# A change to a kernel

A Trainium2 kernel in raw Bass. Each change is traced through the code before it is run; then its result is given, and at the end why.

## The inputs

The reference program's inputs, by name, type and shape:

~~~text
L0_attn_x: float32 [2, 1024, 128]
L0_attn_Wq: float32 [512, 128]
L0_attn_Wk: float32 [512, 128]
L0_attn_Wv: float32 [1024, 128]
L0_attn_Wa: float32 [1024, 128]
L0_attn_ba: float32 [1024]
L0_attn_Wb: float32 [8, 128]
L0_attn_bb: float32 [8]
L0_attn_Wg: float32 [1024, 128]
L0_attn_Wo: float32 [128, 1024]
L0_attn_qc_w: float32 [512, 1, 4]
L0_attn_qc_b: float32 [512]
L0_attn_kc_w: float32 [512, 1, 4]
L0_attn_kc_b: float32 [512]
L0_attn_vc_w: float32 [1024, 1, 4]
L0_attn_vc_b: float32 [1024]
L0_attn_ln_w: float32 [128]
L0_attn_ln_b: float32 [128]
L0_ffn_router_w: float32 [8, 128]
L0_ffn_w1: float32 [128, 1536]
L0_ffn_w2: float32 [1536, 128]
L1_attn_w_kv_down: float32 [128, 128]
L1_attn_w_kv_up: float32 [128, 2048]
L1_attn_w_q: float32 [128, 1024]
L1_attn_w_out: float32 [1024, 128]
L1_ffn_W_router: float32 [128, 8]
L1_ffn_b_router: float32 [8]
L1_ffn_W1: float32 [8, 128, 512]
L1_ffn_b1: float32 [8, 512]
L1_ffn_W2: float32 [8, 512, 128]
L1_ffn_b2: float32 [8, 128]
~~~

## The kernel

This version passes the check below. Parts that the changes do not touch are left out, as marked.

~~~python
from contextlib import ExitStack
import concourse.bass as bass
from concourse import mybir
F32 = mybir.dt.float32
BF16 = mybir.dt.bfloat16
I32, U32 = mybir.dt.int32, mybir.dt.uint32
ALU = mybir.AluOpType
ACT = mybir.ActivationFunctionType
AX = mybir.AxisListType
P = 128
B, T, C = 2, 1024, 128
NT = B * T // P
H, DK, DV, TAPS = 8, 64, 128, 4
G = H * DK // P
TS = 64
NS = T // TS
CH = 16
NC = TS // CH
BK = 4
NB = CH // BK
# ... lines 21 to 34 stand in the diff
    def __init__(self, engine, semaphore):
        self.engine, self.semaphore, self.count = engine, semaphore, 0
    def step(self, instruction):
        self.count += 1
        instruction.then_inc(self.semaphore, 1)
        self.engine.wait_ge(self.semaphore, self.count)
def stage_end(nc, sems):
    numbers = sorted(s.num for s in sems)
    first = [n for n in numbers if n - 1 not in numbers]
    last = [n for n in numbers if n + 1 not in numbers]
    for lo, hi in zip(first, last):
        nc.gpsimd.sem_clear(range(lo, hi + 1))
    nc.all_engine_barrier()
def make_constants(nc, pool, made, cst):
    ch = Chain(pool, made)
    select = nc.gpsimd.affine_select
    for name, value in (("ident", 1.0), ("centre", 1.0 / P - 1.0)):
        fill = 0.0 if name == "ident" else 1.0 / P
        ch.step(nc.gpsimd.memset(cst[name][:, :], value))
        ch.step(select(out=cst[name][:, :], in_=cst[name][:, :], pattern=[[-1, P]], compare_op=ALU.is_equal,
                       fill=fill, base=0, channel_multiplier=1))
    ch.step(nc.gpsimd.memset(cst["eps"][:, :], EPS))
    ch.step(nc.gpsimd.memset(cst["minus_half"][:, :], -0.5))
    ch.step(nc.gpsimd.memset(cst["mean_rows"][:, :], 1.0 / P))
    ch.step(nc.gpsimd.memset(cst["head_sum"][:, :], 0.0))
    for h in range(2):
        ch.step(nc.gpsimd.memset(cst["head_sum"][DK * h:DK * h + DK, h:h + 1], 1.0))
def make_masks(nc, ch, cst):
    select = nc.gpsimd.affine_select
    ch.step(nc.gpsimd.memset(cst["head_masks"][:, :, :], -1.0 / DK))
    for part in range(2):
        for i in range(NB):
            rows = slice(BK * H * i, BK * H * (i + 1))
            v = cst["head_masks"][rows, part, :].rearrange("p (i h s) -> p i h s", i=NB, h=H)
            ch.step(select(out=v, in_=v, pattern=[[0, NB], [-BK, H], [0, BK]], compare_op=ALU.is_ge, fill=0.0,
                           base=0, channel_multiplier=1))
            ch.step(select(out=v, in_=v, pattern=[[0, NB], [BK, H], [0, BK]], compare_op=ALU.is_ge, fill=0.0,
                           base=BK - 1, channel_multiplier=-1))
            if part == 0:
                ch.step(nc.gpsimd.memset(v[:, 0:i + 1], 0.0))
            else:
                if i:
                    ch.step(nc.gpsimd.memset(v[:, 0:i], 0.0))
                ch.step(select(out=v[:, i], in_=v[:, i], pattern=[[BK, H], [1, BK]], compare_op=ALU.is_ge,
                               fill=0.0, base=0, channel_multiplier=-1))
    ch.step(nc.gpsimd.memset(cst["pair_rows"][:, :], -1.0 / DK))
    for i in range(NB):
        v = cst["pair_rows"][BK * H * i:BK * H * (i + 1), :]
        ch.step(select(out=v, in_=v, pattern=[[-2 * BK, G]], compare_op=ALU.is_ge, fill=0.0, base=0,
                       channel_multiplier=1))
        ch.step(select(out=v, in_=v, pattern=[[2 * BK, G]], compare_op=ALU.is_ge, fill=0.0, base=2 * BK - 1,
                       channel_multiplier=-1))
    ch.step(nc.gpsimd.memset(cst["above_diag"][:, :], 0.0))
    ch.step(select(out=cst["above_diag"][:, :], in_=cst["above_diag"][:, :], pattern=[[-1, P]],
                   compare_op=ALU.is_ge, fill=-1e30, base=0, channel_multiplier=1))
    ch.step(nc.gpsimd.memset(cst["lower"][:, :, :], 1.0))
    ch.step(select(out=cst["lower"][:, :, :], in_=cst["lower"][:, :, :], pattern=[[1, NE], [-1, NE]],
                   compare_op=ALU.is_gt, fill=0.0, base=0, channel_multiplier=0))
    ch.step(nc.gpsimd.memset(cst["ident16"][:, :], 1.0))
    ch.step(select(out=cst["ident16"][:, :], in_=cst["ident16"][:, :], pattern=[[-1, P]],
                   compare_op=ALU.is_equal, fill=0.0, base=0, channel_multiplier=1))
def delta_attention(nc, cst, ps, d, res):
    with ExitStack() as ctx:
# ... lines 98 to 104 left out
        N = B * TS
        HALF = 4 * N
# ... lines 107 to 112 left out
        wo = sb("wo", [P, H, C])
# ... lines 114 to 124 left out
        with ExitStack() as once:
            wraw = once.enter_context(nc.sbuf_tensor("wraw", [P, 2 * G * P + H * DV], F32))
            wtap = once.enter_context(nc.sbuf_tensor("wtap", [P, TAPS, 2 * G * P + H * DV], F32))
            with nc.Block() as block:
                @block.sync
                def _(sp):
# ... lines 131 to 142 left out
                    sp.dma_start(wo[:, :, :], d["WoT"]).then_inc(load_wo, 16)
# ... lines 144 to 155 left out
                    nc.vector.memset(kq[:, :, :, :, :, :, :, :, :].rearrange("p f b c q i g h s -> p (f b c q i g h s)"), 0.0)
                    dve.wait_ge(load_x, 16 * 3)
                    for j in range(TAPS):
                        dve.wait_ge(load_tap[j], 16)
                        nc.vector.tensor_tensor(taps[:, j, :], wraw[:, :], wtap[:, j, :], ALU.mult)
                    dve.wait_ge(load_b, 16 * 3)
                    nc.vector.tensor_scalar(bias_a[:, 1, :], bias_a[:, 0, :], 0.5, None, ALU.mult)
                    nc.vector.tensor_scalar(bias_a[:, 2, :], bias_a[:, 0, :], -1.0, None, ALU.mult)
                    nc.vector.tensor_scalar(bias_b[:, 1:2], bias_b[:, 0:1], 0.5, None, ALU.mult)
        qk = sb("qk", [P, 2 * G, B, TS])
        vd = sb("vd", [P, 2, H, B, TS])
        th = sb("th", [P, H, B, TS])
        ex = sb("ex", [P, H, B, TS])
        di = sb("di", [P, 3, HB * NC, CH])
        rr = sb("rr", [P, H, B, TS])
        near = sb("near", [P, G, B, NBLK, 6])
        gn = sb("gn", [P, H, B, NBLK, 6])
        tmp = sb("tmp", [P, HB * NBLK, 2, 2])
        gq = sb("gq", [P, 4, 2, P])
        kt = sb("kt", [P, 2, P])
        kfull = sb("kfull", [P, 4, G, P])
        ends = sb("ends", [HB * NC, DV])
        decay = sb("decay", [P, DS, B, G, DV])
        ends_dram = nc.dram_tensor("ends_dram", (2, HB * NC, DV), F32).ap()
        prod = sb("prod", [P, B, H, BK, BK])
        w = sb("w", [P, B, NB, H, BK])
        wt = sb("wt", [P, B, P])
        o = vd
        gate = sb("gate", [P, H * N])
        cs = sb("cs", [P, H * N])
        sq = sb("sq", [P, H * N])
        NEAR = B * NBLK * 6
        PART = H * N // 4
        var_rows = sb("var_rows", [P, PART])
        rstd = sb("rstd", [P, H])
        rate_rows = sb("rate_rows", [H, N])
        rates_dram = nc.dram_tensor("rates_dram", (2, H, N), F32).ap()
        var_dram = nc.dram_tensor("var_dram", (2, 4, PART), F32).ap()
        rstd_dram = nc.dram_tensor("rstd_dram", (2, P, H), F32).ap()
        near_rows = sb("near_rows", [P, NEAR])
        near_dram = nc.dram_tensor("near_dram", (2, P, NEAR), F32).ap()
        names = ("ring_done ring_act ring_dve rates_stored near_stored var_stored var_in rstd_stored rates_in0 rates_in1 near_in0 near_in1 rstd_in near_done copied m_done scaled normed rstd_done gated "
                 "prepared d_done r_made diag_made kt_made k_kept ends_stored masks_made masks_chain")
        S = {n: sem("a_" + n) for n in names.split()}
        two = lambda n: [sem(f"a_{n}{b}") for b in range(B)]
        z_ready, w_ready, wt_ready, wt_kept = two("z_ready"), two("w_ready"), two("wt_ready"), two("wt_kept")
        p_ready, s_ready, s_back, o_ready, o_kept = (two("p_ready"), two("s_ready"), two("s_back"), two("o_ready"),
                                                     two("o_kept"))
        decay_in = [[sem(f"a_decay_in{b}{k}") for k in range(DS)] for b in range(B)]
        dve_chain, pool_chain = sem("a_dve_chain"), sem("a_pool_chain")
        every = list(S.values()) + [dve_chain, pool_chain] + decay_in[0] + decay_in[1]
        for pair in (z_ready, w_ready, wt_ready, wt_kept, p_ready, s_ready, s_back, o_ready, o_kept):
            every += pair
        PRODUCTS = tuple(f"p{j}" for j in range(2 * NC))
        BY_DVE = ("wo",) + PRODUCTS
        BOTH = [["k0.0"], ["k0.1"], ["k1.0"], ["k1.1", "p0"],
                ["q0.0"], ["q0.1"], ["b", "a0"], ["n", "a1", "p1"],
                ["wo.0"], ["wo.1"], ["a2"], ["a3", "p2"],
                ["g0.0"], ["g0.1"], ["c0"], ["p3"],
                ["g1.0"], ["g1.1"], ["c1"], ["p4"],
                ["var", "q1.0"], ["q1.1"], ["v0.0"], ["v0.1", "p5"],
# ... lines 217 to 223 stand in the diff
        def columns(n):
            return PAD + min(max(n, 0), NS - 1) * TS
        def bank(ring, f, item):
            return ps[:, BANKS[(ring.done(f, item) - 1) % len(BANKS)], :]
        def product_of(f, j):
            return NC * f + (j + 1) // 2, 1 - j % 2
        def pe_item(pe, ring, f, nx, name, at_next, at_last):
            item, _, half = name.partition(".")
            r = ring.done(f, item)
            out = bank(ring, f, item)
            if r > len(BANKS) and half != "1":
                vector, count = ring.kept(r - len(BANKS))
                pe.wait_ge(S["ring_dve" if vector else "ring_act"], count)
            kind, j = item[0], item[-1]
            if item == "var":
                vector, count = ring.kept(ring.done(f, "c1"))
                pe.wait_ge(S["ring_act"], count)
                for u in range(4):
                    mm = pe.matmul(out[32 * u:32 * u + 32, 0:PART], lhsT=cst["mean_rows"][:, :],
                                   rhs=sq[:, u * PART:(u + 1) * PART], start=True, stop=True, skip_group_check=True)
            elif kind == "p":
                cc, b = product_of(f, int(j))
                if cc % NC == 0 and cc:
                    pe.wait_ge(S["copied"], 16 * (cc // NC))
                keys = kq[:, cc // NC % 2, b, cc % NC, :, :, :, :, :].rearrange("p q i g h s -> p (q i g h s)")
                pe.matmul(out[:, 0:2 * P], lhsT=keys[:, 0:P], rhs=keys, start=True, stop=True, skip_group_check=True)
                mm = pe.transpose(out[:, 2 * P:3 * P], keys[:, 0:P], cst["ident"][:, :])
            elif item == "wo":
                pe.wait_ge(S["gated"], 2 * f + 2)
                for h in {"0": range(H // 2), "1": range(H // 2, H)}[half]:
                    mm = pe.matmul(out[:, 0:C], lhsT=cs[:, h * N:(h + 1) * N], rhs=wo[:, h, :], start=(h == 0), stop=(h == H - 1))
            elif item == "dt":
                pe.wait_ge(S["d_done"], f + 1)
                mm = pe.transpose(out[0:HB * NC, 0:P], di[:, 2 * nx, :, CH - 1], cst["ident"][:, :])
            elif kind == "g":
                x = xT[:, :, columns(at_last):columns(at_last) + TS]
                for u in {"0": range(2), "1": range(2, 4)}[half]:
                    h = 4 * int(j) + u
                    mm = pe.matmul(out[:, u * N:(u + 1) * N].rearrange("p (b t) -> p b t", b=B), lhsT=wg[:, h * P:(h + 1) * P],
                                   rhs=x, start=True, stop=True, skip_group_check=True)
            elif kind == "c":
                of = o[:, nx, :, :, :].rearrange("p h b t -> p (h b t)")
                mm = pe.matmul(out, lhsT=cst["centre"][:, :], rhs=of[:, int(j) * HALF:(int(j) + 1) * HALF], start=True, stop=True)
            elif item == "n":
                pe.wait_ge(S["near_done"], 3 * (f + 1))
                for g in range(G):
                    mm = pe.matmul(out[32 * g:32 * g + 32, 0:NEAR], lhsT=cst["head_sum"][:, :],
                                   rhs=near[:, g, :, :, :].rearrange("p b n e -> p (b n e)"), start=True, stop=True,
                                   skip_group_check=True)
            elif item == "b":
                mm = pe.matmul(out[0:H, 0:N].rearrange("p (b t) -> p b t", b=B), lhsT=wb[:, :],
                               rhs=xT[:, :, columns(at_next):columns(at_next) + TS], start=True, stop=True, skip_group_check=True)
            else:
                for u in range(2) if half == "" else [int(half)]:
                    part = out[:, u * N:(u + 1) * N].rearrange("p (b t) -> p b t", b=B)
                    t = 2 * int(j) + u
                    if kind in "qkv":
                        t += {"q": 0, "k": G, "v": 2 * G}[kind]
                        for tap in range(TAPS):
                            mm = pe.matmul(part, lhsT=taps[:, tap, t * P:(t + 1) * P],
                                           rhs=xT[:, :, columns(at_next) - LOOK + tap:columns(at_next) - LOOK + tap + TS], start=(tap == 0),
                                           stop=(tap == TAPS - 1), skip_group_check=True)
                    else:
                        mm = pe.matmul(part, lhsT=wa[:, t * P:(t + 1) * P], rhs=xT[:, :, columns(at_next):columns(at_next) + TS], start=True, stop=True,
                                       skip_group_check=True)
            if half != "0":
                mm.then_inc(S["ring_done"], 1)
        def act_item(act, ring, f, nx, name):
            item, _, half = name.partition(".")
            if item == "wo" or half == "0":
                return
            act.wait_ge(S["ring_done"], ring.done(f, item))
            out = bank(ring, f, item)
            if item in PRODUCTS:
                cc, b = product_of(f, int(item[-1]))
                n = B * cc + b
                if n >= 3:
                    act.wait_ge(S["k_kept"], n - 2)
                nc.scalar.copy(kt[:, n % 2, :], out[:, 2 * P:3 * P]).then_inc(S["kt_made"], 1)
                return
            kind, j = item[0], item[-1]
            run = nc.scalar.activation
            if item == "var":
                if f >= 1:
                    act.wait_ge(S["var_stored"], 16 * f)
                last_one = nc.scalar.copy(var_rows[:, :], out[:, 0:PART])
            elif item == "b":
                if f >= 1:
                    act.wait_ge(S["rates_stored"], 16 * f)
                last_one = run(rate_rows[:, :], out[0:H, 0:N], ACT.Tanh, bias=bias_b[:, 1:2], scale=0.5)
            elif item == "n":
                if f >= 1:
                    act.wait_ge(S["near_stored"], 16 * f)
                last_one = nc.scalar.mul(near_rows[:, :], out[:, 0:NEAR], 0.5 / DK)
            elif item == "dt":
                if f >= 1:
                    act.wait_ge(S["ends_stored"], 16 * f)
                last_one = nc.scalar.copy(ends[:, :], out[0:HB * NC, 0:P])
            elif kind == "g":
                if j == "0":
                    act.wait_ge(S["gated"], 2 * f + 2)
                part = gate[:, int(j) * HALF:(int(j) + 1) * HALF]
                last_one = run(part, out, ACT.Tanh, scale=0.5)
            elif kind == "c":
                part = slice(int(j) * HALF, (int(j) + 1) * HALF)
                nc.scalar.copy(cs[:, part], out)
                last_one = run(sq[:, part], out, ACT.Square)
            else:
                if item == "k0" and f >= 1:
                    act.wait_ge(S["copied"], 16 * f)
                if item == "a0" and f >= 1:
                    act.wait_ge(S["m_done"], f)
                for u in range(2):
                    part = out[:, u * N:(u + 1) * N].rearrange("p (b t) -> p b t", b=B)
                    t = 2 * int(j) + u
                    if kind == "q":
                        last_one = run(qk[:, t, :, :], part, ACT.Silu, bias=conv_b[:, t:t + 1])
                    elif kind == "k":
                        last_one = run(qk[:, G + t, :, :], part, ACT.Silu, bias=conv_b[:, G + t:G + t + 1])
                    elif kind == "v":
                        last_one = run(vd[:, nx, t, :, :], part, ACT.Silu, bias=conv_b[:, 2 * G + t:2 * G + t + 1])
                    else:
                        run(th[:, t, :, :], part, ACT.Tanh, bias=bias_a[:, 1, t:t + 1], scale=0.5)
                        last_one = run(ex[:, t, :, :], part, ACT.Exp, bias=bias_a[:, 2, t:t + 1], scale=-1.0)
            last_one.then_inc(S["ring_act"], 1)
        flat = lambda x: x[:, :, :, :].rearrange("p h b t -> p (h b t)")
        def wait_kept(engine, ring, f, item):
# ... lines 351 to 357 stand in the diff
                    dve.wait_ge(S["rstd_in"], 16 * f)
                nc.vector.tensor_tensor(cs[:, part], cs[:, part], sq[:, part], ALU.mult).then_inc(S["scaled"], 1)
            if q in (5, 6) and post:
                part = slice((q - 5) * HALF, (q - 4) * HALF)
                dve.wait_ge(S["normed"], f + 1)
                if f:
                    wait_kept(dve, ring, f - 1, f"g{q - 5}")
                stt(out=cs[:, part], in0=gate[:, part], scalar=1.0, in1=cs[:, part], op0=ALU.add, op1=ALU.mult).then_inc(
                    S["gated"], 1)
            if q == 11 and post:
                dve.wait_ge(S["ring_done"], ring.done(f, "wo"))
                tile = res[:, at_last + 1:at_last + 2, :]
                nc.vector.tensor_tensor(tile, tile, bank(ring, f, "wo")[:, 0:C].unsqueeze(1), ALU.add).then_inc(S["ring_dve"], 1)
            if not pre:
                return
            decay_steps = {8: (0, 0), 9: (1, 0), 10: (2, 0), 12: (3, 0), 16: (0, 1), 17: (1, 1), 18: (2, 1), 19: (3, 1)}
            if q in decay_steps:
                decays_piece(dve, ch, ring, f, nx, *decay_steps[q])
            inverse_steps = {13: [(1, 0)], 14: [(0, 0), (2, 0)], 15: [(3, 0)], 20: [(4, 0)], 21: [(5, 0)],
                             22: [(6, 0), (0, 1)], 23: [(1, 1)], 24: [(2, 1)], 25: [(3, 1)], 26: [(4, 1), (5, 1)], 27: [(6, 1)],
                             28: [(7, 2)], 29: [(8, 2)], 30: [(9, 2), (10, 2)], 31: [(11, 2)]}
            for step, half in inverse_steps.get(q, []):
                inverse_piece(dve, ch, ring, f, nx, step, half)
        tt, ts, stt = nc.vector.tensor_tensor, nc.vector.tensor_scalar, nc.vector.scalar_tensor_tensor
        def decays_piece(dve, ch, ring, f, nx, step, half):
            part = slice(half * HALF, (half + 1) * HALF)
            D, inv = (di[:, m, :, :].rearrange("p n t -> p (n t)")[:, part] for m in (2 * nx, 1))
            t = flat(th)[:, part]
            if step == 0:
                wait_kept(dve, ring, f, "a3" if half else "a1")
                if f >= 1 and half == 0:
                    dve.wait_ge(S["prepared"], 2 * f)
                ch.step(ts(inv, flat(ex)[:, part], 1.0, None, ALU.add))
            if step == 1:
                ch.step(stt(out=D, in0=t, scalar=1.0, in1=inv, op0=ALU.add, op1=ALU.mult))
            if step == 2:
                ch.step(ts(D, D, -0.25, 1.0, ALU.mult, ALU.add))
                ch.step(stt(out=D, in0=t, scalar=1.0, in1=D, op0=ALU.add, op1=ALU.mult))
            if step == 3:
                dve.wait_ge(S[f"rates_in{half}"], 16 * (f + 1))
                r = flat(rr)[:, part]
                stt(out=r, in0=r, scalar=1.0, in1=inv, op0=ALU.add, op1=ALU.mult).then_inc(S["r_made"], 1)
        def inverse_piece(dve, ch, ring, f, nx, step, half):
            blocks = slice(0, HB * NBLK) if half == 2 else slice(half * HB * NBLK // 2, (half + 1) * HB * NBLK // 2)
            R = rr[:, :, :, :].rearrange("p h b (n i) -> p (h b n) i", i=BK)[:, blocks]
            NN = gn[:, :, :, :, :].rearrange("p h b n e -> p (h b n) e")[:, blocks]
            M = mt[:, nx, blocks, :, :].rearrange("p n i j -> p n (i j)")
            t0, t1 = tmp[:, blocks, 0, :], tmp[:, blocks, 1, :]
            if step in (0, 1):
                dve.wait_ge(S[f"near_in{half}"], 16 * (f + 1))
                dve.wait_ge(S["r_made"], 2 * f + half + 1)
            if step == 0:
                ch.step(tt(NN[:, :, 0:3], NN[:, :, 0:3], R[:, :, 1:4], ALU.mult))
            if step == 1:
                ch.step(tt(NN[:, :, 3:5], NN[:, :, 3:5], R[:, :, 2:4], ALU.mult))
            if step == 2:
                ch.step(tt(NN[:, :, 5:6], NN[:, :, 5:6], R[:, :, 3:4], ALU.mult))
            if step == 3:
                ch.step(stt(out=M[:, :, 4:16:5], in0=NN[:, :, 0:3], scalar=-0.5, in1=R[:, :, 0:3], op0=ALU.mult, op1=ALU.mult))
            if step == 4:
                ch.step(tt(t0, NN[:, :, 3:5], R[:, :, 0:2], ALU.mult))
# ... lines 419 to 449 left out
        def pool_prepare(pool, ring, f, nx, part, after=None):
            if part == "near":
# ... lines 452 to 460 left out
            h = part
# ... lines 462 to 499 left out
        def sp_spread_rates(sp, ring, f, nx):
# ... lines 501 to 508 left out
            for half in range(2):
                heads = slice(half * H // 2, (half + 1) * H // 2)
                sp.dma_start(rr[:, heads, :, :].rearrange("p h b t -> p (h b t)"),
                             rates_dram[nx, heads, :].rearrange("h n -> (h n)").partition_broadcast(P)).then_inc(S[f"rates_in{half}"], 16)
# ... lines 513 to 515 left out
                sp.dma_start(gn[:, heads, :, :, :].rearrange("p (g r) b n e -> p g (r b n e)", r=2),
                             rows.rearrange("g r e -> g (r e)").partition_broadcast(P)).then_inc(S[f"near_in{half}"], 16)
# ... lines 518 to 536 left out
        with nc.Block() as block:
# ... lines 538 to 555 left out
            def _(act):
                for item in only_pre.order:
# ... lines 558 to 580 left out
            def _(dve):
                ch = Chain(dve, dve_chain)
                dve.wait_ge(load_wo, 16)
                nc.vector.tensor_scalar(wo[:, :, :], wo[:, :, :], 0.5, None, ALU.mult)
                for q in range(32):
                    dve_piece(dve, ch, only_pre, 0, 0, q, 0)
                    if q == 19:
                        scan(ch, nc.vector.tensor_tensor, 0, 0)
                dve.wait_ge(z_ready[0], 1)
                dve.wait_ge(S["masks_made"], 1)
                dve_masks(0, first_products, w_ready[0])
        stage_end(nc, every)
        halves = [(NC * f + j // 2, j % 2, f, j) for f in range(NS) for j in range(2 * NC)]
        last_chunk = NC * NS - 1
        def z_of(b):
            return ps[:, b, 0:P].rearrange("p (i h s) -> p i h s", i=NB, h=H)
        with nc.Block() as block:
            @block.tensor
            def _(pe):
                halves_of_v = (slice(0, DV // 2), slice(DV // 2, DV))
                def start(cc, b):
                    f, c = cc // NC, cc % NC
                    if c == 0 and f >= 1:
                        pe.wait_ge(S["prepared"], 2 * f)
                    if cc >= 1:
                        pe.wait_ge(o_kept[b], cc)
                    vdc = vd[:, f % 2, :, b, :].rearrange("p h (c i s) -> p c i h s", c=NC, s=BK)
                    pe.matmul(z_of(b), lhsT=cst["ident"][:, :], rhs=vdc[:, c], start=True, stop=False,
                              skip_group_check=True)
                    if cc >= 1:
                        pe.wait_ge(s_ready[b], cc)
                    zo = ps[:, b, 0:2 * P].rearrange("p (i g e) -> p i g e", i=2 * NB, g=G)
                    for g in range(G):
                        for half in halves_of_v:
                            mm = pe.matmul(zo[half, :, g, :], lhsT=state[:, b, g, half],
                                           rhs=kq[:, f % 2, b, c, :, :, g, :, :].rearrange("p q i h s -> p (q i) (h s)"),
                                           start=False, stop=(g == G - 1), skip_group_check=True)
                    mm.then_inc(z_ready[b], 1)
                turned = []
                def turn(cc, b, i):
                    pe.wait_ge(w_ready[b], NB * cc + i + 1)
                    if turned:
                        pe.wait_ge(*turned[-1])
                    pe.transpose(ps[:, 2, 0:P], w[:, b, :, :, :].rearrange("p i h s -> p (i h s)"),
                                 cst["ident"][:, :]).then_inc(wt_ready[b], 1)
                    turned.append((wt_kept[b], NB * cc + i + 1))
                def take_off(cc, b, i):
                    n = B * cc + b
                    pe.wait_ge(wt_kept[b], NB * cc + i + 1)
                    if i == 0 and n >= 1:
                        first = cc - 1 + b
                        wait_kept(pe, both, first // NC, f"p{2 * (first % NC) + 1 - b}")
                    cols = slice(BK * H * (i + 1), BK * H * (i + 2))
                    pe.matmul(ps[:, b, cols], lhsT=wt[:, b, :], rhs=gq[:, n % 4, 0, cols], start=False, stop=True,
                              skip_group_check=True).then_inc(z_ready[b], 1)
                def finish(cc, b):
                    n = B * cc + b
                    pe.wait_ge(wt_kept[b], NB * (cc + 1))
                    pe.matmul(ps[:, b, P:2 * P], lhsT=wt[:, b, :], rhs=gq[:, n % 4, 1, :], start=False, stop=True,
                              skip_group_check=True).then_inc(o_ready[b], 1)
                    if n >= 1:
                        pe.wait_ge(S["k_kept"], n)
                    if cc >= 1:
                        pe.wait_ge(s_back[b], cc)
                    for g in range(G):
                        mm = pe.matmul(ps[:, 4 + b, g * P:(g + 1) * P], lhsT=kfull[:, n % 4, g, :], rhs=wt[:, b, :],
                                       start=False, stop=True, skip_group_check=True)
# ... lines 648 to 654 stand in the diff
                    if cy >= 0:
                        turn(cy, y, 2)
                    ring(0)
                    if cy >= 0:
                        take_off(cy, y, 2)
                    turn(cc, x, 0)
                    ring(1)
                    take_off(cc, x, 0)
                    if cy >= 0:
                        turn(cy, y, 3)
                    ring(2)
                    turn(cc, x, 1)
                    if cy >= 0:
                        finish(cy, y)
                    take_off(cc, x, 1)
                    ring(3)
                turn(last_chunk, 1, 2)
                take_off(last_chunk, 1, 2)
                turn(last_chunk, 1, 3)
                finish(last_chunk, 1)
            @block.sync
            def _(sp):
                for cc in range(NC * NS):
                    f, c = cc // NC, cc % NC
                    if f and c == 0:
# ... lines 680 to 694 stand in the diff
                for cc, x, f, j in halves:
                    nx = 1 - f % 2
                    if j or f:
                        of, oj = (f, j - 1) if j else (f - 1, 2 * NC - 1)
# ... lines 699 to 713 stand in the diff
            def _(act):
                def keep(cc, b, i):
                    act.wait_ge(wt_ready[b], NB * cc + i + 1)
                    if i == 0 and cc >= 1:
                        act.wait_ge(p_ready[b], cc)
                    rows = slice(BK * H * i, BK * H * (i + 1))
                    nc.scalar.copy(wt[rows, b, :], ps[rows, 2, 0:P]).then_inc(wt_kept[b], 1)
                def put_back(cc, b):
                    act.wait_ge(s_ready[b], cc + 1)
# ... lines 723 to 729 stand in the diff
                        keep(cy, y, 2)
                    ring(0)
                    keep(cc, x, 0)
                    ring(1)
                    if cy >= 0:
                        keep(cy, y, 3)
                    keep(cc, x, 1)
                    ring(2)
                    ring(3)
                    if cc >= 1:
# ... lines 740 to 746 stand in the diff
            @block.vector
            def _(dve):
                ch = Chain(dve, dve_chain)
                def solve(cc, b, i):
                    f, c = cc // NC, cc % NC
                    dve.wait_ge(z_ready[b], NB * cc + i + 1)
                    if f and c == 0 and i == 0:
                        dve.wait_ge(S["m_done"], f)
                        dve.wait_ge(S["diag_made"], 2 * f)
                    zi = z_of(b)[:, i].unsqueeze(2).to_broadcast([P, H, BK, BK])
                    mtc = mt[:, f % 2, :, :, :].rearrange("p (h b n) i j -> p h b n i j", h=H, b=B)
                    ch.step(nc.vector.tensor_tensor(prod[:, b, :, :, :], zi, mtc[:, :, b, NB * c + i, :, :], ALU.mult))
                    if i == 0 and cc >= 1:
                        dve.wait_ge(wt_ready[b], NB * cc)
                    nc.vector.tensor_reduce(w[:, b, i, :, :], prod[:, b, :, :, :], axis=AX.X,
                                            op=ALU.add).then_inc(w_ready[b], 1)
                def outputs(cc, b):
                    f, c = cc // NC, cc % NC
                    dve.wait_ge(o_ready[b], cc + 1)
                    oc = o[:, f % 2, :, b, :].rearrange("p h (c i s) -> p c h i s", c=NC, s=BK)
                    nc.vector.tensor_tensor(oc[:, c], ps[:, b, P:2 * P].rearrange("p (i h s) -> p h i s", i=NB, h=H),
                                            dd_of(f % 2)[:, :, b, c], ALU.mult).then_inc(o_kept[b], 1)
                def update(cc, b):
                    dve.wait_ge(p_ready[b], cc + 1)
                    dve.wait_ge(decay_in[b][cc % DS], 32 * (cc // DS + 1))
                    nc.vector.tensor_tensor(state[:, b, :, :], ps[:, 4 + b, :].rearrange("p (g v) -> p g v", g=G),
                                            decay[:, cc % DS, b, :, :], ALU.mult).then_inc(s_ready[b], 1)
                for cc, x, f, j in halves:
                    def piece(k):
                        dve_piece(dve, ch, both, f, 1 - f % 2, 4 * j + k, max(f - 2, -1))
                    y, cy = 1 - x, cc - 1 + x
                    if cy >= 0:
                        solve(cy, y, 2)
                    if j or f:
                        of, oj = (f, j - 1) if j else (f - 1, 2 * NC - 1)
                        pc, pb = product_of(of, oj)
                        dve.wait_ge(S["kt_made"], B * pc + pb)
                        dve_masks(B * pc + pb, bank(both, of, f"p{oj}"), S["ring_dve"])
                    solve(cc, x, 0)
                    piece(0)
                    if cy >= 0:
                        solve(cy, y, 3)
                    piece(1)
                    solve(cc, x, 1)
                    piece(2)
                    if cy >= 0:
                        outputs(cy, y)
                    piece(3)
                    if cy >= 0:
                        update(cy, y)
                solve(last_chunk, 1, 2)
                solve(last_chunk, 1, 3)
                outputs(last_chunk, 1)
                update(last_chunk, 1)
        stage_end(nc, every)
        with nc.Block() as block:
            @block.tensor
            def _(pe):
                for item in only_post.names:
                    pe_item(pe, only_post, 0, 1, item, 0, NS - 1)
                for item in only_post.slots[0]:
                    pe_item(pe, only_post, 1, 1, item, 0, NS - 1)
            @block.scalar
            def _(act):
                act_norm(act, only_post, 0)
                for item in only_post.order:
# ... lines 813 to 822 left out
            def _(dve):
                ch = Chain(dve, dve_chain)
                for f in range(2):
                    for q in range(32):
                        dve_piece(dve, ch, only_post, f, 1, q, NS - 2 + f)
# ... lines 828 to 894 left out
def route(nc, ctx, cst, ps, xT, wr, bias, comb, name):
    with ExitStack() as own:
        def sb(n, shape):
            return own.enter_context(nc.sbuf_tensor(f"{name}_{n}", shape, F32))
        score, shifted, part = sb("score", [P, NT, NE]), sb("shifted", [P, NT, NE]), sb("part", [P, NT, NE])
# ... lines 900 to 905 left out
        with nc.Block() as block:
# ... lines 907 to 913 left out
            def _(act):
# ... lines 915 to 917 left out
                else:
                    act.wait_ge(shift_done, 1)
                    nc.scalar.activation(part[:, :, :], shifted[:, :, :], ACT.Exp).then_inc(exp_done, 1)
            @block.vector
            def _(dve):
# ... lines 923 to 926 left out
                else:
# ... lines 928 to 932 left out
                    value = part
# ... lines 934 to 951 left out
def experts(nc, ctx, cst, ps, xT, res, comb, w1, w2, widths, b1, b2, name):
# ... lines 953 to 957 left out
    with ExitStack() as own:
# ... lines 959 to 965 left out
        sems = {n: ctx.enter_context(nc.semaphore(f"{name}_{n}")) for n in
                "up rect_a rect_v relu_done kept_v down added start turned turned_kept bias_done chain".split()}
        total = first[NE]
        squared = b1 is None
        with nc.Fori(0, NT // QT // PASSES) as it:
            def part(s):
                return PASSES * it + s
            def hidden(E):
                s, e = divmod(E, NE)
# ... lines 975 to 977 left out
            with nc.Block() as block:
                @block.tensor
                def _(pe):
                    def up(E):
                        for m, M in hidden(E):
# ... lines 983 to 987 left out
                            pe.matmul(ps[:, m % 4, :], lhsT=w1[:, m * P:(m + 1) * P], rhs=xT[:, bass.ts(part(E // NE), 512)],
# ... lines 989 to 1046 left out
                def _(dve):
# ... lines 1048 to 1063 left out
                    def begin(s):
                        mine = res[:, bass.ts(part(s), QT), :]
# ... lines 1066 to 1076 left out
                    for E in range(PASSES * NE):
                        s, e = divmod(E, NE)
# ... lines 1079 to 1087 left out
                        if e == NE - 1:
                            dve.wait_ge(sems["added"], QT * (E + 1))
                            ch.step(nc.vector.tensor_copy(res[:, bass.ts(part(s), QT), :], acc[:, :, :]))
                            if s + 1 < PASSES:
                                begin(s + 1)
            stage_end(nc, list(sems.values()))
# ... lines 1094 to 1096 left out
def softmax_attention(nc, ctx, cst, ps, weights, xT, yT, blank):
    HD = AH * AD
    wdown, wq, wkv = weights
    with ExitStack() as own:
# ... lines 1101 to 1114 left out
        fill_made, filled = sem("fill_made"), sem("filled")
# ... lines 1116 to 1120 left out
        every = [fill_made, filled, lat_done, lat_kept, piece_done, piece_kept_a, piece_kept_v, s_done, max_done, exp_done, recip_done,
# ... lines 1122 to 1141 left out
        def kept_chunk(w, c):
            count = sum(x == by_scalar[c] for x in by_scalar)
            return by_scalar[c], w * count + sum(x == by_scalar[c] for x in by_scalar[:c + 1])
# ... lines 1145 to 1149 left out
        def slot_pieces(w):
# ... lines 1151 to 1154 left out
            return list(range(lo, lo + (1 if s % 2 else 2)))
# ... lines 1156 to 1159 left out
        with nc.Block() as block:
            @block.tensor
            def _(pe):
# ... lines 1163 to 1177 left out
                def wait_kept_chunk(w, c):
                    by_act, count = kept_chunk(w, c)
                    pe.wait_ge(t_kept_a if by_act else t_kept_v, count)
# ... lines 1181 to 1323 left out
            def _(sp):
                slots = blank[2].rearrange("(k p) e -> p k e", p=P)
                sp.wait_ge(fill_made, 2)
                sp.dma_start(slots[:, :, 0:C], blank[1][:, :].unsqueeze(1).to_broadcast(
                    [P, slots.shape[1], C])).then_inc(filled, 16)
                sp.dma_start(slots[:, :, C:ROW], blank[0][:, :].bitcast(F32).unsqueeze(2),
                             allow_slow_non_contiguous=True).then_inc(filled, 16)
                sp.wait_ge(filled, 32)
# ... lines 1332 to 1341 left out
            def _(dve):
# ... lines 1343 to 1352 left out
                for n, piece in list(enumerate(FIRST))[8:]:
# ... lines 1354 to 1379 left out
BLOCKS = TOP * NT // HALVES + NE - 1
# ... lines 1381 to 1384 left out
def sparse_experts(nc, ctx, cst, ps, wout, yT, res, xT, weights, loads, blank, out):
# ... lines 1386 to 1390 left out
    with ExitStack() as own:
        def sb(n, shape, dt=F32):
            return own.enter_context(nc.sbuf_tensor("s_" + n, shape, dt))
        names = ("made wr_in w_in proj_done centred squared summed rooted in_done turned xT_kept logits "
                 "sel_done pos_done slotted row_kept table_done x_turned xb_kept up_done rect_a rect_v "
                 "staged down_done y_kept gaps exp_done out_centred out_squared "
                 "out_summed out_rooted out_done out_stored pool_chain chain").split()
        S = {n: ctx.enter_context(nc.semaphore("s_" + n)) for n in names}
# ... lines 1399 to 1402 left out
        before, ones = sb("before", [P, P]), sb("ones", [P, P])
        count_i, count = sb("count_i", [P, BLOCKS], I32), sb("count", [P, BLOCKS])
        small_i, region, order = sb("small_i", [P, 2, NE], I32), sb("region", [P, NE]), sb("order", [P, NE])
# ... lines 1406 to 1440 left out
        with nc.Block() as block:
            @block.sync
            def _(sp):
# ... lines 1444 to 1456 left out
                for k in range(K):
                    g, kk = divmod(k, BLOCKS)
# ... lines 1459 to 1472 left out
            def _(pool):
# ... lines 1474 to 1491 left out
                ch.step(nc.gpsimd.tensor_copy(order[:, :], small_i[:, 1, :]))
# ... lines 1493 to 1499 left out
                nc.gpsimd.tensor_copy(count[:, :], count_i[:, :]).then_inc(S["made"], 1)
# ... lines 1501 to 1606 left out
            def _(act):
# ... lines 1608 to 1644 left out
                for k in range(K):
                    g, kk = divmod(k, BLOCKS)
# ... lines 1647 to 1656 left out
            def _(dve):
# ... lines 1658 to 1673 left out
                def pick(s, w):
# ... lines 1675 to 1678 left out
                    ch.step(tt(hit[:, :, :], hit[:, :, :], order[:, :].unsqueeze(1).to_broadcast(square), ALU.mult))
# ... lines 1680 to 1693 left out
                def place_rows(s):
                    g, i = divmod(s, PG)
# ... lines 1696 to 1703 left out
                def count_blocks(g):
                    ch.step(tt(held[:, :], seen[:, g, PG, :], region[:, :], ALU.subtract))
                    by = [P, NE, NT // HALVES]
                    ch.step(ts(steps[:, :], count[:, :], float(P), float(g * STRETCH), ALU.mult, ALU.add))
                    ch.step(ts(start[:, :], count[:, :], float(P), None, ALU.mult))
# ... lines 1709 to 1716 left out
                def make_table(g):
                    mine = slice(g * BLOCKS, (g + 1) * BLOCKS)
                    by = [P, BLOCKS, NE]
                    ch.step(tt(passed[:, :, :], upto[:, :].unsqueeze(1).to_broadcast(by),
                               count[:, :].unsqueeze(2).to_broadcast(by), ALU.is_le))
# ... lines 1722 to 1798 left out
                for k in range(K):
                    g, kk = divmod(k, BLOCKS)
# ... lines 1801 to 1880 left out
def lay_out(i):
    import numpy as np
    a = {k: np.asarray(v) for k, v in i.items()}
    x = a["L0_attn_x"]
    pre = "L0_attn_"
    chan = lambda v, n: v.reshape(n, P).T
    taps = np.concatenate([a[pre + n + "_w"][:, 0, :] for n in ("qc", "kc", "vc")], 0).T
    rows = lambda w: w.reshape(-1, P, C).transpose(1, 0, 2)
    return {
        "xT": x.transpose(2, 0, 1), "x_tok": x.reshape(B, NT, TS, C).transpose(0, 2, 1, 3).reshape(P, NT, C),
        "WqT": a[pre + "Wq"].T, "WkT": a[pre + "Wk"].T, "WvT": a[pre + "Wv"].T, "WaT": a[pre + "Wa"].T,
        "WgT": a[pre + "Wg"].T, "WbT": a[pre + "Wb"].T,
        "WoT": a[pre + "Wo"].reshape(C, H, DV).transpose(2, 1, 0), "taps": taps,
        "conv_b": np.concatenate([chan(a[pre + n + "_b"], m) for n, m in (("qc", G), ("kc", G), ("vc", H))], 1),
        "ba": chan(a[pre + "ba"], H), "bb": a[pre + "bb"][:, None], "ln_w": a[pre + "ln_w"][:, None], "ln_b": a[pre + "ln_b"][:, None],
# ... lines 1896 to 1901 left out
def kernel(**inputs):
# ... lines 1903 to 1906 left out
    arrays = {"in_" + k: np.ascontiguousarray(v) for k, v in lay_out(inputs).items()}
    d = {k[3:]: nc.dram_tensor(k, v.shape, F32, kind="ExternalInput").ap() for k, v in arrays.items()}
# ... lines 1909 to 1912 left out
~~~

## The check

Each version is built for the chip and then run in the instruction-level simulator with its race detector on. The run must end, and the outputs must be finite and agree with the reference within bounds. A version can fail by a data race, a semaphore race, a deadlock, NaN or inf, wrong values, a read of memory that it has not written, or a refusal by the build. The simulator fills memory that was never written with NaN and refuses most reads of bytes that still belong to an earlier tile.

## Change 1, to the kernel above

~~~diff
--- before.py
+++ after.py
@@ -21,14 +21,25 @@
 EPS = 1e-5
 LOOK = TAPS - 1
 class Ring:
-    def __init__(self, slots, by_vector):
-        self.slots, self.by_vector = slots, by_vector
+    def __init__(self, slots, by_vector, ending=None):
+        self.slots, self.by_vector, self.ending = slots, by_vector, ending or slots
         self.names = [name for part in slots for name in part]
-        self.order = list(dict.fromkeys(name.split(".")[0] for name in self.names))
+        self.order = self.items(slots)
+        self.last_order = self.items(self.ending)
+    @staticmethod
+    def items(slots):
+        return list(dict.fromkeys(name.split(".")[0] for part in slots for name in part))
+    def slots_of(self, f):
+        return self.ending if f == NS - 1 else self.slots
+    def order_of(self, f):
+        return self.last_order if f == NS - 1 else self.order
     def done(self, f, item):
-        return f * len(self.order) + self.order.index(item) + 1
+        return f * len(self.order) + self.order_of(f).index(item) + 1
     def kept(self, count):
-        filled = [self.order[k % len(self.order)] for k in range(count)]
+        f, n = divmod(count, len(self.order))
+        if f >= NS:
+            f, n = NS - 1, count - (NS - 1) * len(self.order)
+        filled = self.order * f + self.order_of(f)[:n]
         vector = filled[-1] in self.by_vector
         return vector, sum((item in self.by_vector) == vector for item in filled)
 class Chain:
@@ -217,7 +228,7 @@
                 ["v1.0"], ["v1.1"], ["v2.0"], ["v2.1", "p6"],
                 ["v3.0"], ["v3.1"], ["dt"], ["p7"]]
         POST = ("wo", "g0", "g1", "c0", "c1", "var")
-        both = Ring(BOTH, BY_DVE)
+        both = Ring(BOTH, BY_DVE, [[x for x in part if x.split(".")[0] in POST + PRODUCTS] for part in BOTH])
         only_pre = Ring([[x for x in part if x.split(".")[0] not in POST + PRODUCTS] for part in BOTH], BY_DVE)
         only_post = Ring([["wo.0", "wo.1"], ["g0.0", "g0.1", "g1.0", "g1.1", "c0", "c1", "var"]], BY_DVE)
         BANKS = (3, 6, 7)
@@ -351,7 +362,7 @@
             vector, count = ring.kept(ring.done(f, item))
             engine.wait_ge(S["ring_dve" if vector else "ring_act"], count)
         def dve_piece(dve, ch, ring, f, nx, q, at_last):
-            post, pre = "wo" in ring.order, "k0" in ring.order
+            post, pre = "wo" in ring.order_of(f), "k0" in ring.order_of(f)
             if q in (0, 1) and post:
                 part = slice(q * HALF, (q + 1) * HALF)
                 if f:
@@ -648,7 +659,7 @@
                     mm.then_inc(p_ready[b], 1)
                 for cc, x, f, j in halves:
                     def ring(k):
-                        for item in both.slots[4 * j + k]:
+                        for item in both.slots_of(f)[4 * j + k]:
                             pe_item(pe, both, f, 1 - f % 2, item, f + 1, f - 1)
                     y, cy = 1 - x, cc - 1 + x
                     start(cc, x)
@@ -680,15 +691,15 @@
                         sp_store_ends(sp, both, f - 1, f)
                         sp.wait_ge(S["ends_stored"], 16 * f)
                     sp_load_decay(sp, cc)
-                    if c == 1:
+                    if c == 1 and f < NS - 1:
                         sp_spread_rates(sp, both, f, 1 - f % 2)
                     if c == NC - 1:
                         sp_spread_rstd(sp, both, f)
                 sp.wait_ge(S["rstd_in"], 16 * NS)
                 for half in range(2):
-                    sp.wait_ge(S[f"rates_in{half}"], 16 * NS)
+                    sp.wait_ge(S[f"rates_in{half}"], 16 * (NS - 1))
                 for half in range(2):
-                    sp.wait_ge(S[f"near_in{half}"], 16 * NS)
+                    sp.wait_ge(S[f"near_in{half}"], 16 * (NS - 1))
             @block.gpsimd
             def _(pool):
                 ch = Chain(pool, pool_chain)
@@ -699,15 +710,16 @@
                         pc, pb = product_of(of, oj)
                         pool.wait_ge(S["kt_made"], B * pc + pb)
                         pool_keys(pool, pc, pb)
-                    if j == 1:
+                    if j == 1 and f < NS - 1:
                         pool_prepare(pool, both, f, nx, "near")
-                    if j == 5:
+                    if j == 5 and f < NS - 1:
                         scan(ch, nc.gpsimd.tensor_tensor, f, nx)
                     if j == 6:
                         pool_rstd(pool, ch, both, f)
+                    if j == 6 and f < NS - 1:
                         pool_prepare(pool, both, f, nx, 0, (S["k_kept"], B * pc + pb))
                         pool_prepare(pool, both, f, nx, 1)
-                    if j == 7:
+                    if j == 7 and f < NS - 1:
                         pool_values(pool, both, f, nx, 0)
                         pool_values(pool, both, f, nx, 1)
             @block.scalar
@@ -723,7 +735,7 @@
                     nc.scalar.copy(ps[:, 4 + b, :].rearrange("p (g v) -> p g v", g=G), state[:, b, :, :]).then_inc(s_back[b], 1)
                 for cc, x, f, j in halves:
                     def ring(k):
-                        for item in both.slots[4 * j + k]:
+                        for item in both.slots_of(f)[4 * j + k]:
                             act_item(act, both, f, 1 - f % 2, item)
                     y, cy = 1 - x, cc - 1 + x
                     if cy >= 0:
@@ -740,7 +752,7 @@
                         put_back(cc - 1, x)
                     if j == 0:
                         act_norm(act, both, f)
-                    if j in (3, 4):
+                    if j in (3, 4) and f < NS - 1:
                         act_diagonal(act, f, 1 - f % 2, j - 3)
                 keep(last_chunk, 1, 2)
                 keep(last_chunk, 1, 3)
~~~

### Trace

1. The diff, hunk by hunk.
- `Ring`: new `ending`, `last_order`, `slots_of`, `order_of`; `done` and `kept` are recomputed. This feeds every count on `ring_done`, `ring_act`, `ring_dve` and the bank choice in `BANKS = (3, 6, 7)`.
- `both` gets an ending list that holds only `POST + PRODUCTS`.
- `dve_piece`: `post, pre` come from `order_of(f)`.
- PE `ring(k)` uses `slots_of(f)`.
- SP: `sp_spread_rates` is skipped at f = 15; the final waits on `rates_in*` and `near_in*` drop to `16 * (NS - 1)`.
- Pool: `near`, `scan`, `pool_prepare` 0/1 and `pool_values` are skipped at f = 15; `pool_rstd` stays.
- ACT `ring(k)` uses `slots_of(f)`; `act_diagonal` is skipped at f = 15.

2. Constants. NS = 1024/64 = 16, NC = 4, 2·NC = 8 values of j, 32 slots. The full order has 31 items: k0 k1 p0 q0 b a0 n a1 p1 wo a2 a3 p2 g0 c0 p3 g1 c1 p4 var q1 v0 p5 v1 v2 p6 v3 dt p7. Recounted by name that is 29: k0, k1, q0, q1 (4), a0 to a3 (4), v0 to v3 (4), b, n, dt (3), six POST, eight products. So len(order) = 29. Nine go by the vector engine, 20 by ACT. The ending order has 14: p0 p1 wo p2 g0 c0 p3 g1 c1 p4 var p5 p6 p7. The comprehension keeps all 32 parts, some empty, so index `4 * j + k` up to 31 is valid.

3. `done`. For f < 15 it is unchanged. For f = 15 the base is 15·29 = 435, so p0 = 436, wo = 438, c1 = 444, var = 446, p7 = 449. PE increments `ring_done` once per item (`if half != "0"`), so the counts run on from 435 without a gap. Banks are `(done - 1) % 3`, and PE, ACT and DVE all take them through `bank`, so they agree.

4. `kept`. Does the new `divmod` give the old list? At count = 29, f = 1 and n = 0, so `filled` is one full order ending in p7, as before. At count = 435, f = 15 and n = 0: `order * 15 + []` ends in p7 of frame 14, vector count 135. At count = 449, `divmod` gives (15, 14): all of `last_order`, vector count 135 + 9 = 144. The branch `f >= NS` needs count ≥ 464 and is never taken. For `only_pre` and `only_post`, `ending or slots` makes both orders equal, and f stays at 0 or 1.

5. Does any call ask `done(15, item)` for an item not in the ending, which would raise at build time? The printed callers at f = 15 are `pe_item` and `act_item` over `slots_of`, `wait_kept(pe, both, first // NC, "p…")`, `bank(both, of, f"p{oj}")`, and `wo`, `c1`. All are in the ending. `decays_piece` asks for a1 and a3, but `if not pre: return` precedes it, and `pre` is false at f = 15. `sp_store_ends(sp, both, f - 1, f)` reaches frame 14 at most. The bodies of `pool_rstd`, `sp_spread_rstd`, `act_norm` and `dve_masks` are left out. The first three also serve the normalisation path of POST items; `act_norm(act, only_post, 0)` runs on a ring with POST items only.

6. Bank reuse in frame 15. PE waits `ring.kept(r - 3)` before writing. With items removed, the item three back changes. Could this close a cycle? The slots are p0@3, p1@7, wo@8/9, p2@11, g0@12/13, c0@14, p3@15, g1@16/17, c1@18, p4@19, var@20, p5@23, p6@27, p7@31.
- p0 waits on frame 14's count 433 (v3), p1 on dt, wo on frame 14's p7. That product is kept by `dve_masks` at the start of f = 15, j = 0.
- p2@11 (end of j = 2) waits on p0, masked at the start of j = 1.
- g0@12 (j = 3) waits on p1, masked at j = 2.
- c0@14 waits on wo, kept at `q == 11`, `piece(3)` of j = 2.
- p3@15 waits on p2, masked by DVE at the start of j = 3 after `solve(cy, y, 2)`. That needs `kt_made` from ACT slot 11 and `z_ready` from the j = 2 `take_off`, both earlier on PE.
- g1 waits on g0, c1 on c0, var on g1: ACT items in earlier slots.
- p4@19 waits on p3, masked at the start of j = 4, again ahead of PE's `ring(3)`.
- p5 waits on c1, p6@27 on p4, and p7@31 on var.
Every wait points to work issued earlier in slot order, so no cycle forms.

7. The product bank is read by ACT (`kt` copy) and by DVE (`dve_masks`). DVE waits `kt_made >= B * pc + pb` first. With `product_of(f, 0)` = (4f, 1), n = 8f + 1, and the n-th copy makes `kt_made` = n, so ACT's read is complete. The `ring_dve` increment therefore covers both readers. All eight products remain in frame 15, so these counts hold. p7 has cc = 64, waits `copied >= 256` and reads `kq[:, 0]`. The incrementer of `copied` is left out; the diff shows no removed line naming it.

8. Waits that fall away with the removed blocks, and increments still awaited.
- `prepared`: PE waits `2 * f` at f ≤ 15, maximum 30, produced in frames up to 14.
- `m_done >= f` and `diag_made >= 2 * f` at f = 15 come from frames 0 to 14: `act_diagonal` ran 2·15 = 30 times.
- `d_done`, `near_done`, `r_made`, `rates_in`, `near_in` at index f + 1 are awaited only in pre items, which vanish together at f = 15.
- SP final waits: `sp_spread_rates` now runs for f = 0 to 14, each adding 16 to each of the four semaphores, so 240 = 16·15. Both sides match, and the DMAs are complete before `stage_end` clears.
- `rates_stored` and `near_stored`: the stores stand in left-out lines of `sp_spread_rates`, ahead of the broadcasts that read the stored DRAM. `ends_stored` reaches 240 and SP waits for `16 * f`.

9. Could a removed wait have ordered a write that remains? `c0` reads `o[:, nx]`, which is `vd[:, 0]` at f = 15. In the old code v0 to v3 overwrote it later; removing them removes writers only. `c0@14` follows `start` waits `o_kept[b] >= cc` on PE at j ≤ 3 (cc = 60, 61), which cover frame 14's outputs. `cs`, `sq` and `gate` keep their waits: `gated`, `wait_kept(f - 1, "g…")`, and `ring_act` for `c1`. ACT's `g0` still waits `gated >= 2 * f + 2`. `pool_prepare`'s `k_kept` wait goes with its own work; `pool_keys` keeps its `kt_made` wait.

10. Does the last block need the dropped results? It runs `only_post` with nx = 1: g at `columns(15)`, and c on `o[:, 1]`, written by `outputs` in frame 15. `decay` for cc 60 to 63 comes from frame 14's `dt`. The dropped work prepared frame 16 on clamped columns. Its one surviving consumer is p7 on `kq[:, 0]`, which was zeroed by the memset and refilled in earlier frames, so it is written and finite. Its results serve n = 128, and `finish` stops at n = 127. The lines that fill `kq` are left out.

11. Weighing. No printed line gives a fault. Counts, banks and final waits agree. The riskiest access is PE's write of p3 and p4 into a bank whose product was masked in the same half-step. It is closed by `pe.wait_ge(S["ring_dve" if vector else "ring_act"], count)` with the count from the new `kept`. The remaining risk lies in left-out lines around `copied` and `kq`, where a deadlock or a data race would rank first. The forecast is a pass.

Verdict before the run: it passes the check (chance of passing: 77 in 100).

### Result

The version deadlocked.

~~~text
DeadlockException: Deadlock detected!
simulate(): machine quiescent with 14 timeline(s) still parked — deadlock:
  The program has branches, so an instruction said to be still to come may never run.
  Core 0: PE is stuck at I-7770 (Matmult, kernel.py:260): a_copied (Sem124) is 240 and must be >= 256. Everything found on this core that adds to it has run; PL I-9888 (TensorCopy, kernel.py:482) is the last in program order.
  Core 0: PL is stuck at I-17199 (EventSemaphore, just before kernel.py:57): barrier_Pool_Activation_PE_DVE_SP_gather (Sem96) is 1 and must be >= 4. SP I-17208 (Drain, just before kernel.py:531) would add 1, but comes 1 instruction after I-17197, where SP is stuck; 46 more instructions would add to it.
  Core 0: ACT is stuck at I-12840 (EventSemaphore, just before kernel.py:313): a_ring_done (Sem110) is 448 and must be >= 449. PE I-7771 (Matmult, kernel.py:261) would add 1, but comes 1 instruction after I-7770, where PE is stuck; 7 more instruction
~~~

## Trying a fix

PE's line says `a_copied` is 240 and must reach 256, with every found increment run; the last is Pool's TensorCopy at line 482, likely in `pool_prepare`. In frame 15, `product_of(15, 7)` gives cc = 64, so `p7` waits for 16 * 16. The change guards `pool_prepare` with `f < NS - 1`, leaving 15 * 16 = 240, but its ending list keeps all `PRODUCTS`. Step 7 computed the wait but left its source open. ACT's line, 448 against 449, is the same `p7`; the message is cut there. A repair must drop frame 16's product along with its preparation. Restoring `pool_prepare` would undo the change, and skipping the wait would compute an unused product from stale keys. The other products reach cc = 63 at most, so only `p7` needs removing.

~~~diff
--- before.py
+++ after.py
@@ -229,5 +229,5 @@
                 ["v3.0"], ["v3.1"], ["dt"], ["p7"]]
         POST = ("wo", "g0", "g1", "c0", "c1", "var")
-        both = Ring(BOTH, BY_DVE, [[x for x in part if x.split(".")[0] in POST + PRODUCTS] for part in BOTH])
+        both = Ring(BOTH, BY_DVE, [[x for x in part if x.split(".")[0] in POST + PRODUCTS[:-1]] for part in BOTH])
         only_pre = Ring([[x for x in part if x.split(".")[0] not in POST + PRODUCTS] for part in BOTH], BY_DVE)
         only_post = Ring([["wo.0", "wo.1"], ["g0.0", "g0.1", "g1.0", "g1.1", "c0", "c1", "var"]], BY_DVE)
~~~

Frame 15 then ends at `p6`, `ring_done` 448, and asks for no `copied` count above 240. PE and ACT share the list, and `p7` was last, so earlier counts and banks stay. `take_off` needs frame 15 only to `p6`, and `kt_made` is awaited only to 127; the masks of frame 15's `p7` were never made. The empty last slot remains indexable. A left-out use of `p7`, or a race hidden by the deadlock, is the remaining risk, judged small. Chance of passing: 91 in 100.

The patched version passed the check.

The run confirms that dropping `p7` ends the deadlock and that no race stood behind it; a chip was not tried. The patch cures the fault, since no frame 16 consumes that product, and gives up nothing the change wanted. "Restoring `pool_prepare` would undo the change" is too wide: the call is one part of it, and whether it could run without the other dropped items depends on left-out lines. Attributing the TensorCopy to `pool_prepare` was a guess at left-out lines. By the printed code, skipping `p7` in PE's and ACT's `ring(k)` would also do (not run).

## Why change 1 failed

A count awaited must be reached by increments that still run. The rule comes from the code, where `wait_ge` holds an engine until its count is there, and from the message. Before the change the Pool preparation also ran in the last frame, so the increments kept pace with `p7`'s wait. The incrementing line is left out; that a removed call holds it is inferred from the message, whose 240 is 16 for each of frames 0 to 14. A chip would hang too (not run): the Trainium skill, "Debugging Trainium Hangs", lists unsatisfiable semaphore waits as a cause of hangs.

The trace in hindsight. Step 7 had the deciding wait in hand, then closed on "the diff shows no removed line naming it". A removed call need not name the semaphores it increments.

The printed code pointed the other way. Frame f's p7 waits for 16·(f + 1) before reading the next frame's `kq`, and ACT waits `copied >= 16 * f` before `k0` overwrites `qk`. So `copied` follows the preparation of the next frame, which the diff removes at f = 15.

Step 8 listed the awaited semaphores and left `copied` out. Step 10 called p7 the "one surviving consumer" of the dropped work and checked that its data is written and finite and its results unused, but not that its wait on `copied` is met. Step 6 tested the bank waits for cycles, not for missing increments. In step 11, "No printed line gives a fault" is false, and "Counts, banks and final waits agree" fails for `copied`, although the same step named `copied` as the remaining risk. Step 2's first figure of 31 items is wrong, and its recount to 29 is right. The ring counts of step 3 (29, 435, 449) hold for the failing version; in the patched version the last one is 448.

To carry over. When a change skips the look-ahead work of a pipeline's last trip, evaluate every remaining wait at that trip and compare it with the increments that still run, leaving out those inside the skipped helper calls. An item whose index rolls over into the next trip, as p7 does with cc = 64, belongs to the skipped work.
